# A change to a kernel

A Trainium2 kernel in Tile for eight cores. Each change is traced through the code before it is run; then its result is given, and at the end why.

## The inputs

From the reference program:

~~~python
kernel_name = 'mk_rec_standalone_d1_rec_r8_5ce131'
_drawn_inputs = setup_float32
def setup_float32(seed: int=0):
    np.random.seed(seed)
    _w = jnp.asarray
    def _rec_inputs():
        import jax
        import jax.numpy as jnp
        _rk = jax.random.key(0)
        r_inputs = -0.00171016 + 1.00035 * jax.random.normal(jax.random.fold_in(_rk, 1), (512, 40, 32), jnp.float32)
        return r_inputs
    r_inputs = _rec_inputs()
    def _L0_rec_setup():
        import jax, jax.numpy as jnp
        import numpy as np
        B, F0, K = (256, 40, 32)
        CIN_SIZE = [200, 200]
        def _cin(inputs, params):
            Bb, F0_, Kk = inputs.shape
            res = inputs
            outs = []
            for wq, wk, wv, cw in params:
                x0_wk = inputs * wk
                x0_wv = inputs * wv
                xi_wq = res * wq
                phi = jnp.einsum('bfk,bgk->bkfg', x0_wk, xi_wq)
                alpha = jax.nn.softmax(phi, axis=2)
                x = alpha * jnp.transpose(x0_wv, (0, 2, 1))[:, :, :, None]
                x = x.reshape(Bb, Kk, -1)
                out = jnp.einsum('bkc,cj->bjk', x, cw[0])
                outs.append(out)
                res = out
            cat = jnp.concatenate(outs, axis=1)
            return cat.sum(axis=-1)
        key = jax.random.key(0)
        ks = jax.random.split(key, 1 + 4 * len(CIN_SIZE))
        field_num = [F0] + CIN_SIZE
        d = {'inputs': jax.random.normal(ks[0], (B, F0, K), dtype=jnp.float32)}
        for i in range(len(CIN_SIZE)):
            d[f'wq{i}'] = jax.random.normal(ks[1 + 4 * i], (1, field_num[i], K), dtype=jnp.float32) * 0.05
            d[f'wk{i}'] = jax.random.normal(ks[2 + 4 * i], (1, F0, K), dtype=jnp.float32) * 0.05
            d[f'wv{i}'] = jax.random.normal(ks[3 + 4 * i], (1, F0, K), dtype=jnp.float32) * 0.05
            lim = (6.0 / (F0 * field_num[i] + field_num[i + 1])) ** 0.5
            d[f'cw{i}'] = jax.random.uniform(ks[4 + 4 * i], (1, F0 * field_num[i], field_num[i + 1]), minval=-lim, maxval=lim, dtype=jnp.float32)
        return d
    _L0_rec_all = _L0_rec_setup()
    _L0_rec_in = {k: v for k, v in _L0_rec_all.items() if k in ('wq0', 'wk0', 'wv0', 'cw0', 'wq1', 'wk1', 'wv1', 'cw1')}
    del _L0_rec_all
    return {'r_inputs': r_inputs, 'L0_rec_wq0': _L0_rec_in['wq0'], 'L0_rec_wk0': _L0_rec_in['wk0'], 'L0_rec_wv0': _L0_rec_in['wv0'], 'L0_rec_cw0': _L0_rec_in['cw0'], 'L0_rec_wq1': _L0_rec_in['wq1'], 'L0_rec_wk1': _L0_rec_in['wk1'], 'L0_rec_wv1': _L0_rec_in['wv1'], 'L0_rec_cw1': _L0_rec_in['cw1']}
def setup_float32(seed=0):
    import zlib
    import numpy as np
    out = dict(_drawn_inputs(seed))
    spreads = {}
    factors = {'L0_rec_wq0': 8.0, 'L0_rec_wk0': 8.0, 'L0_rec_wq1': 64.0, 'L0_rec_wk1': 64.0}
    for name, (base, spread) in spreads.items():
        noise = np.random.default_rng([zlib.crc32(name.encode()), seed]).standard_normal(out[name].shape)
        drawn = base * np.exp(spread * noise) if base else spread * noise
        out[name] = jnp.asarray(drawn.astype(out[name].dtype))
    for name, factor in factors.items():
        out[name] = (out[name] * factor).astype(out[name].dtype)
    return out
def setup_inputs():
    return {k: jnp.asarray(v).astype(jnp.bfloat16) for k, v in setup_float32(0).items()}
~~~

## The kernel

This version passes the check below. Parts that the changes do not touch are left out, as marked.

~~~python
import numpy as np
import concourse.bass as bass
import concourse.tile as tile
from concourse import mybir
BF = mybir.dt.bfloat16
F32 = mybir.dt.float32
AF = mybir.ActivationFunctionType
OP = mybir.AluOpType
AX = mybir.AxisListType
def input_shard_spec():
    return {"r_inputs": (("core_a", "core_b", "hbm"), None, None)}
def _consts():
    p = np.arange(128)
    kk = np.arange(16)
    c32 = np.arange(32)
    c16 = np.arange(16)
    cols = {}
    cols["I"] = np.eye(128)
    cols["mkk"] = np.repeat((p[:, None] % 16 == kk[None, :]), 10, axis=1)
    cols["mk16"] = (p[:, None] % 16 == kk[None, :])
    cols["m8"] = (np.arange(40)[None, :] % 8 == p[:, None] // 16)
    cols["SA"] = (p[:, None] % 32 == p[None, :] % 32)
# ... lines 23 to 49 left out
def kernel(tc, ins, outs):
# ... lines 51 to 53 left out
    V, S, T, G = nc.vector, nc.scalar, nc.tensor, nc.gpsimd
    Q = nc.sync
# ... lines 56 to 59 left out
    ftab_d = nc.inline_tensor(ftab, name="ftab")
    def v(t, off, *dims, p0=0, pn=None):
        base = t[:]
        ps, pc = base.ap[0]
        pn = pc - p0 if pn is None else pn
        return bass.AP(base.tensor, base.offset + p0 * ps + off, [[ps, pn]] + [list(q) for q in dims])
    def d(t, off, *dims):
        base = t[:]
        return bass.AP(base.tensor, base.offset + off, [list(q) for q in dims])
    with contextlib.ExitStack() as es:
        P = lambda name, bufs, **kw: es.enter_context(tc.tile_pool(name=name, bufs=bufs, **kw))
# ... lines 71 to 77 left out
        pb = P("pb", 1, space=bass.MemoryType.PSUM)
        def bankA():
            return pa.tile([128, 512], F32, name="pa")
        def bankB():
            return pb.tile([128, 512], F32, name="pb")
        def bankL2():
            return big.tile([128, 2, 512], F32, name="big")
        def bankL():
            t = big.tile([128, 2, 512], F32, name="big")
            return t[:, 0, :]
        S.preload_act_table_set("natural_log_exp_and_others")
        ct = cp.tile([128, ctab.shape[1]], BF, name="ct")
        ft = cp.tile([128, ftab.shape[1]], F32, name="ft")
        xn = cp.tile([80, 32, 32], BF, name="xn")
        wn = cp.tile([80, 5, 32], BF, name="wn")
        wqn = cp.tile([100, 2, 32], BF, name="wqn")
        NC1 = cn["SA"][0]
        NC2 = cn["Q0"][0]
        def C(n, p0=0, pn=128):
            o, w = cn[n]
            return ct[p0:p0 + pn, o:o + w]
        def CB(n, *dims):
            a = C(n)
            return bass.AP(a.tensor, a.offset, [list(a.ap[0])] + [list(q) for q in dims])
        def F(n, j=0, w=1):
            o, _ = fn[n]
            return ft[:, o + j:o + j + w]
        Q.dma_start(out=xn[:, 0:8, :], in_=d(x, 0, [32, 80], [2560, 8], [1, 32]))
        S.dma_start(out=wn[0:40, 0, :], in_=ins["L0_rec_wk0"][0, :, :])
        Q.dma_start(out=ct[:, 0:NC1], in_=ctab_d[:, 0:NC1])
        S.dma_start(out=wn[0:40, 1, :], in_=ins["L0_rec_wq0"][0, :, :])
        Q.dma_start(out=wn[0:40, 2, :], in_=ins["L0_rec_wv0"][0, :, :])
        S.dma_start(out=ft[:], in_=ftab_d[:])
        Q.dma_start(out=wn[40:80, 2, :], in_=ins["L0_rec_wv0"][0, :, :])
        S.dma_start(out=wn[0:40, 3, :], in_=ins["L0_rec_wk1"][0, :, :])
        Q.dma_start(out=ct[:, NC1:NC2], in_=ctab_d[:, NC1:NC2])
        S.dma_start(out=wqn[:], in_=d(ins["L0_rec_wq1"], 0, [32, 100], [3200, 2], [1, 32]))
        S.dma_start(out=wn[0:40, 4, :], in_=ins["L0_rec_wv1"][0, :, :])
        cw0a = cp.tile([128, 10, 200], BF, name="cw0a")
        cw0b = cp.tile([128, 3, 200], BF, name="cw0b")
        cw1a = cp.tile([128, 50, 200], BF, name="cw1a")
        cw1b = cp.tile([80, 20, 200], BF, name="cw1b")
        vsel = [cp.tile([128, 8, 192], BF, name=f"vsel{i}") for i in range(2)]
        dB = cp.tile([128, 32 * 160], BF, name="dB")
        qn = cp.tile([128, 32, 40], BF, name="qn")
        qbb = cp.tile([128, 32, 4, 8], BF, name="qbb")
        mine = cp.tile([128, 400], BF, name="mine")
# ... lines 125 to 131 left out
        Bd = dp.tile([8, 40, 200], BF, name="Bd")
        Vd = dp.tile([4, 4, 40, 128], BF, name="Vd")
        Wd = dp.tile([4, 4, 4, 4, 384], BF, name="Wd")
        Qd = [dp.tile([8, 128, 200], BF, name=f"Qd{h}") for h in range(4)]
        Rd = [dp.tile([128, 200], BF, name=f"Rd{q}") for q in range(16)]
        Xd = [dp.tile([16, 64, 200], BF, name=f"Xd{h}") for h in range(4)]
        def cwload(gate, gate2):
# ... lines 139 to 141 left out
            for fj in range(4):
                G.dma_start(out=v(cw0a, 0, [200, 10], [1, 200], p0=32 * fj, pn=32),
                            in_=d(cw0, fj * 80000, [200, 32], [8000, 10], [1, 200]))
            G.dma_start(out=xn[:, 8:32, :], in_=d(x, 16 * 1280, [32, 80], [2560, 24], [1, 32]))
            G.dma_start(out=d(Bd, 0, [200, 40], [8000, 8], [1, 200]), in_=d(cw0, 6400, [8000, 40], [200, 8], [1, 200]))
            for c in range(4):
                o, n = (0, 600) if c < 3 else (400, 200)
                G.dma_start(out=v(cw0b, o, [1, n], p0=32 * c, pn=32),
                            in_=d(Bd, C0[c] * 200 + o, [2000, 4], [8000, 8], [1, n]))
            Q.dma_start(out=ct[:, NC2:], in_=ctab_d[:, NC2:])
        wt = {}
        def weights(l):
            wd = hp.tile([40, 2, 2, 8, 16], BF, name="wd", bufs=1)
            V.tensor_copy(v(wd, 0, [128, 4], [16, 8], [1, 16]), v(wn, l * 96, [16, 4], [0, 8], [1, 16], pn=40))
            yield
            ws = bankB()
            for i in range(4):
                kh, b2 = divmod(i, 2)
# ... lines 160 to 165 left out
            if l == 0:
                wt["wks"] = cp.tile([128, 2, 40], F32, name="wks")
                wt["wq0s"] = cp.tile([128, 2, 2, 40], BF, name="wq0s")
            else:
                wt["wv1m"] = cp.tile([128, 2, 2, 2, 40], BF, name="wv1m")
# ... lines 171 to 177 left out
        def weights1():
            wqd = hp.tile([100, 2, 2, 16, 8], BF, name="wqd", tag="qq", bufs=2)
            V.tensor_copy(v(wqd, 0, [128, 4], [8, 16], [1, 8]), v(wqn, 0, [16, 4], [1, 16], [0, 8]))
            yield
            wqp = bankL()
            for gh in range(2):
                for kh in range(2):
# ... lines 185 to 187 left out
            wq1r = cp.tile([128, 400], BF, name="wq1r")
            V.tensor_copy(wq1r[:], wqp[:, 0:400])
            wt["wq1r"] = wq1r
        def run(g):
            for _ in g:
                pass
        st = {}
        NOSYNC = mybir.DependencyInfo(mybir.DependencyClass.NoSync, mybir.DependencyReason.DATA)
        def urgent(i):
            st["urgent"] = i
        def behind(i):
            if "urgent" in st:
                tc.add_manual_dep(i.ins, st["urgent"].ins.name, NOSYNC, reason="issued behind the step PE waits for")
        hi = tc.high_priority
        def vload(h0, n):
            for h in range(h0, h0 + n):
                vn = hp.tile([80, 2, 16, 8], BF, name="vn", bufs=2)
                V.tensor_tensor(v(vn, 0, [128, 2], [1, 8], [8, 16]), v(xn, h * 256, [16, 2], [32, 8], [1, 16]),
                                v(wn, 64, [16, 2], [0, 8], [1, 16]), OP.mult)
                Q.dma_start(out=d(Vd, h * 20480, [128, 80], [10240, 2], [1, 128]), in_=vn[:])
            for c in range(4):
                Q.dma_start(out=d(Wd, c * 24576 + h0 * 1536, [384, n * 4], [6144, 4], [1, 384]),
                            in_=d(Vd, h0 * 20480 + C0[c] * 128, [5120, n * 4], [1280, 4], [1, 384]))
        def vread(h):
            vxa = hp.tile([128, 4, 10, 128], BF, name="vxa", bufs=1)
            for i in range(4):
                Q.dma_start(out=v(vxa, i * 1280, [1, 1280]), in_=d(Vd, h * 20480 + i * 5120, [1280, 4], [0, 32], [1, 1280]))
            vxb = hp.tile([128, 4, 384], BF, name="vxb", bufs=1)
            Q.dma_start(out=v(vxb, 0, [1, 1536]), in_=d(Wd, h * 1536, [6144, 16], [0, 8], [1, 1536]))
            st["vx", h] = vxa, vxb
        def preheat(n):
            L = bankL2()
            for u in range(n):
                T.matmul(L[:, u % 2, 0:400], lhsT=C("I"), rhs=ct[:, 0:400], start=True, stop=True, skip_group_check=True)
        def prep(h, steady=False):
            first, second = h == 0, h == 1
            xd = hp.tile([80, 8, 2, 8, 16], BF, name="xd", tag="xd", bufs=1)
            with hi():
                (G if second else V).tensor_copy(v(xd, 0, [128, 16], [16, 8], [1, 16]), v(xn, h * 256, [16, 16], [0, 8], [1, 16]))
            yield 1
            xi = bankB() if steady else bankA()
            for g in range(8):
                for i in range(4):
# ... lines 231 to 233 left out
            xr = hp.tile([128, 32, 40], BF, name="xr", bufs=4)
            q0 = hp.tile([128, 32, 40], BF, name="q0", bufs=1)
            a0s = hp.tile([128, 8, 40], BF, name="a0s", bufs=1)
            a1d = hp.tile([128, 8, 40, 2], BF, name="a1d", bufs=4)
            def amake(l):
                tmp = hp.tile([128, 8, 40], F32, name="atmp", bufs=1)
                V.tensor_tensor(tmp[:], v(xi, 0, [40, 8], [1, 40]), v(wt["wks"], l * 40, [0, 8], [1, 40]), OP.mult)
                mx = hp.tile([128, 8], F32, name="amx", bufs=2)
                V.tensor_reduce(mx[:], tmp[:], AX.X, OP.max)
                if l == 0:
                    V.tensor_tensor(a0s[:], tmp[:], v(mx, 0, [1, 8], [0, 40]), OP.subtract)
                else:
                    V.tensor_tensor(a1d[:], v(tmp, 0, [40, 8], [1, 40], [0, 2]), v(mx, 0, [1, 8], [0, 40], [0, 2]), OP.subtract)
            def rep(u):
                L = big.tile([128, 2, 512], F32, name="big")
                for w in range(16):
                    g, i = divmod(u * 16 + w, 4)
                    kh, b2 = divmod(i, 2)
                    T.matmul(L[:, w // 8, w % 8 * 40:w % 8 * 40 + 40], lhsT=v(xd, (g * 2 + kh) * 128, [1, 128]),
                             rhs=C("I", 0, 80)[:, b2 * 40:b2 * 40 + 40], start=True, stop=True, skip_group_check=True)
                S.copy(v(xr, u * 640, [320, 2], [1, 320]), v(L, 0, [512, 2], [1, 320]))
            def qmake(u):
                V.tensor_tensor(v(q0, u * 640, [160, 4], [1, 160]), v(xr, u * 640, [160, 4], [1, 160]),
                                v(wt["wq0s"], 0, [0, 4], [1, 160]), OP.mult)
            def qpos(both=True):
                if both:
                    V.tensor_scalar(v(qn, 0, [1, 1280]), v(q0, 0, [1, 1280]), 0.0, None, OP.max)
                for fj in range(4):
                    V.tensor_scalar(v(qbb, fj * 8, [32, 32], [1, 8]), v(q0, 32, [40, 32], [1, 8]),
                                    F("mfj", fj), 0.0, OP.mult, OP.max)
            if first:
                rep(0)
                w0 = weights(0)
                next(w0)
                next(w0)
                rep(1)
                run(w0)
                amake(0)
                yield
# ... lines 273 to 293 left out
            else:
                yield 1
            ab = bankB()
            for i in range(4):
                for fj in range(4):
                    T.matmul(ab[32 * fj:32 * fj + 32, i * 80:i * 80 + 80], lhsT=C("I")[:, 32 * i:32 * i + 32],
                             rhs=v(a0s, fj * 10, [40, 8], [1, 10]), start=True, stop=True, skip_group_check=True)
            aB = hp.tile([128, 8, 4, 10], BF, name="aB", bufs=1)
# ... lines 302 to 304 left out
            st["e0", h] = (ep.tile([128, 4, 10, 128], BF, name="e0a", bufs=2), ep.tile([128, 4, 3, 128], BF, name="e0b", bufs=2))
            for hh in range(2):
                V.tensor_tensor(v(dB, hh * 2560, [160, 16], [10, 16], [1, 10]), v(aB, hh * 160, [10, 16], [0, 16], [1, 10]),
                                CB("mkk", [0, 16], [10, 16], [1, 10]), OP.mult)
                if first and hh == 0:
                    V.tensor_scalar(v(qn, 0, [1, 1280]), v(q0, 0, [1, 1280]), 0.0, None, OP.max)
            if first:
                qpos(False)
                preheat(8)
            yield 0
            if first or second:
                amake(1)
            st["p", h] = True
        def l0unit(h, hh, u):
            e0a, e0b = st["e0", h]
            L = big.tile([128, 2, 512], F32, name="big")
            if u < 4:
                i = u
                for j in range(2):
                    for w in range(2):
                        blk = (hh * 4 + j * 2 + w) * 4 + i
                        for fj in range(4):
                            T.matmul(v(L, j * 512 + w, [32, 10], [2, 16], p0=32 * fj, pn=32),
                                     lhsT=v(qn, blk * 40, [1, 32], p0=32 * fj, pn=32),
                                     rhs=v(dB, blk * 160, [1, 10], [10, 16], p0=32 * fj, pn=32),
                                     start=True, stop=True, skip_group_check=True)
                S.activation(v(e0a, i * 1280 + hh * 4, [2, 2], [8, 160], [1, 2]), v(L, 0, [512, 2], [2, 160], [1, 2]), AF.Exp)
            else:
                for i in range(4):
                    for g in range(4):
                        blk = (hh * 4 + g) * 4 + i
                        for c in range(4):
                            T.matmul(v(L, i * 256 + g, [64, 3], [4, 16], p0=32 * c, pn=32), lhsT=v(qbb, blk * 32, [1, 32]),
                                     rhs=v(dB, blk * 160 + C0[c], [1, 3], [10, 16]), start=True, stop=True, skip_group_check=True)
                S.activation(v(e0b, hh * 4, [384, 4], [8, 48], [1, 4]), v(L, 0, [256, 4], [4, 48], [1, 4]), AF.Exp)
        def l0rest(h, first=False):
            e0a, e0b = st["e0", h]
            vxa, vxb = st["vx", h]
            r0 = hp.tile([128, 2, 512], BF, name="r0", bufs=1)
            def normx(i):
                (G if i in PX else V).tensor_tensor(e0a[:, i], e0a[:, i], vxa[:, i], OP.mult)
            def norm(i):
                V.tensor_tensor(e0a[:, i], e0a[:, i], v(r0, i * 128, [0, 10], [1, 128]), OP.mult)
                if i not in PX:
                    normx(i)
            def normbx():
                (G if 4 in PX else V).tensor_tensor(e0b[:], e0b[:], v(vxb, 0, [384, 4], [1, 384]), OP.mult)
            def normb():
                V.tensor_tensor(e0b[:], e0b[:], v(r0, 512, [128, 4], [0, 3], [1, 128]), OP.mult)
                if 4 not in PX:
                    normbx()
            PX = () if first else ()
            def inv(sp, o, n):
                S.activation(v(sp, 0, [1, n]), v(sp, 0, [1, n]), AF.Ln)
                S.activation(v(r0, o, [1, n]), v(sp, 0, [1, n]), AF.Exp, scale=-1.0)
            def sumb(sp):
                for f in range(3):
                    T.matmul(v(sp, 0, [1, 512]), lhsT=C("SC" if f < 2 else "SB"), rhs=v(e0b, f * 128, [384, 4], [1, 128]),
                             start=(f == 0), stop=(f == 2), skip_group_check=True)
            o0 = hp.tile([128, 4, 200], BF, name="o0", bufs=1)
            qs = hp.tile([128, 4, 2, 200], BF, name="qs", bufs=1)
            Os = {}
            def contract(n0, n1):
                for nn in range(n0, n1):
                    i, n = divmod(nn, 13)
                    i2, w = divmod(i, 2)
                    if n == 0 and w == 0 and not first:
                        Os[i2] = bankB()
                    O, oo = Os[i2], w * 200
                    l, r = (e0a[:, i, n, :], cw0a[:, n, :]) if n < 10 else (e0b[:, i, n - 10, :], cw0b[:, n - 10, :])
                    T.matmul(v(O, oo, [1, 200]), lhsT=l, rhs=r, start=(n == 0), stop=(n == 12), skip_group_check=True)
                    if n == 12 and w == 1:
                        qq = hp.tile([128, 2, 200], BF, name="qq", bufs=2)
# ... lines 378 to 386 left out
                        Q.dma_start(out=d(Qd[h], i2 * 102400, [200, 128], [25600, 4], [1, 200]), in_=v(qs, i2 * 800, [200, 4], [1, 200]))
                        Q.dma_start(out=v(q1, 0, [1, 1600], p0=64 * i2, pn=64), in_=d(Qd[h], i2 * 102400, [1600, 64], [1, 1600]))
            def qsel(gp):
                L = bankL2()
                for g4 in range(4):
                    for i in range(4):
                        T.matmul(L[32 * i:32 * i + 32, g4 // 2, g4 % 2 * 200:g4 % 2 * 200 + 200], lhsT=C(f"Q{gp * 4 + g4}"),
                                 rhs=Os["q", i // 2][:, i % 2, :], start=True, stop=True, skip_group_check=True)
                S.activation(v(q1, gp * 800, [400, 2], [1, 400]), v(L, 0, [512, 2], [1, 400]), AF.Relu)
            st["q1", h] = q1 = hp.tile([128, 8, 200], BF, name="q1")
            if first:
                def total(i, bank):
                    sp = bank()
                    for f in range(10):
                        T.matmul(sp[:, 0:128], lhsT=C("SA"), rhs=e0a[:, i, f, :], start=(f == 0), stop=(f == 9))
                    if i in PX:
                        normx(i)
                    inv(sp, i * 128, 128)
# ... lines 405 to 409 left out
                l0unit(0, 1, 1)
                total(0, bankB)
                norm(0)
                l0unit(0, 0, 4)
# ... lines 414 to 416 left out
                l0unit(0, 1, 2)
                sp = bankB()
                sumb(sp)
                if 4 in PX:
# ... lines 421 to 426 left out
                norm(2)
                total(3, bankB)
                norm(3)
                Os[0], Os[1] = bankL(), bankB()
                preheat(3)
                contract(0, 26)
# ... lines 433 to 438 left out
            else:
                wq1r = wt["wq1r"]
                sp = bankB()
                for f in range(10):
                    T.matmul(sp[:], lhsT=C("SA"), rhs=v(e0a, f * 128, [1280, 4], [1, 128]), start=(f == 0), stop=(f == 9))
# ... lines 444 to 451 left out
                yield 1
                sp = bankL()
                sumb(sp)
                inv(sp, 512, 512)
# ... lines 456 to 481 left out
                yield 1
            pp = bankB()
            for i in range(4):
                T.matmul(pp[32 * h:32 * h + 16, 0:200], lhsT=C(f"sb{i % 2}"), rhs=o0[:, i, :], start=(i == 0), stop=(i == 3))
            with hi():
                V.tensor_copy(mine[32 * h:32 * h + 16, 0:200], pp[32 * h:32 * h + 16, 0:200])
        def l1pre(q):
            h, ql = divmod(q, 4)
            a1d, xr = st["a1d", h], st["xr", h]
            d1 = qp.tile([128, 2, 40, 16], BF, name="d1")
            G.tensor_tensor(v(d1, 0, [16, 80], [2, 8], [1, 2]), v(a1d, ql * 160, [2, 80], [0, 8], [1, 2]),
                            CB("mk16", [0, 80], [2, 8], [1, 2]), OP.mult)
            st["d1", q] = d1
            st["e1", q] = ep.tile([128, 2, 4, 5, 200], BF, name="e1", bufs=3)
        def l1pair(q, n, gs=None):
            h, ql = divmod(q, 4)
            q1, d1, e1 = st["q1", h], st["d1", q], st["e1", q]
            def lmm(o, g, i, f5):
                T.matmul(o, lhsT=v(d1, g * 640 + f5 * 128, [1, 128], p0=32 * i, pn=32),
                         rhs=v(q1, (ql * 2 + g) * 200, [1, 200], p0=32 * i, pn=32), start=True, stop=True, skip_group_check=True)
            Ls = [bankL2() for _ in range(2)]
            for f in range(2 if gs is None else 1):
                for i in range(4):
                    g, f5 = (n // 2, n % 2 * 2 + f) if n < 4 else (f if gs is None else gs, 4)
                    lmm(Ls[i // 2][:, i % 2, f * 200:f * 200 + 200], g, i, f5)
            for j in range(2):
                if n < 4:
                    S.activation(v(e1, n // 2 * 4000 + j * 2000 + n % 2 * 400, [1000, 2], [1, 400]),
                                 v(Ls[j], 0, [512, 2], [1, 400]), AF.Exp)
                elif gs is None:
                    S.activation(v(e1, j * 2000 + 800, [1000, 2], [4000, 2], [1, 200]),
                                 v(Ls[j], 0, [512, 2], [200, 2], [1, 200]), AF.Exp)
                else:
                    S.activation(v(e1, gs * 4000 + j * 2000 + 800, [1000, 2], [1, 200]),
                                 v(Ls[j], 0, [512, 2], [1, 200]), AF.Exp)
        def tailS(g):
            e1 = st["e1", 15]
            sp = bankL()
            for f5 in range(5):
                for b2 in range(2):
                    for t in (2 * g, 2 * g + 1):
                        T.matmul(sp[32 * t:32 * t + 32, 0:200], lhsT=C(f"dK{b2}"),
                                 rhs=v(e1, (t * 2 + b2) * 1000 + f5 * 200, [1, 200]),
                                 start=(f5 == 0 and b2 == 0), stop=(f5 == 4 and b2 == 1), skip_group_check=True)
            st["tsp", g] = sp
        def tailr(sp, g, key):
            lo, n = (0, 128) if g is None else (64 * g, 64)
            S.activation(sp[lo:lo + n, 0:200], sp[lo:lo + n, 0:200], AF.Ln)
            if key not in st:
                st[key] = qp.tile([128, 200], BF, name="r1"), qp.tile([128, 8, 200], BF, name="rr")
            S.activation(st[key][0][lo:lo + n, :], sp[lo:lo + n, 0:200], AF.Exp, scale=-1.0)
        def tailR(g, key):
            r1, rr = st[key]
            L = bankL2()
            for b in range(4):
                T.matmul(L[:, b // 2, b % 2 * 200:b % 2 * 200 + 200], lhsT=C(f"R{b}", 64 * g, 64), rhs=r1[64 * g:64 * g + 64, :],
                         start=True, stop=True, skip_group_check=True)
            S.copy(v(rr, g * 800, [400, 2], [1, 400]), v(L, 0, [512, 2], [1, 400]))
        def tailN(g):
            e1, rr = st["e1", 15], st["t", 15][1]
            for t in (2 * g, 2 * g + 1):
                V.tensor_tensor(v(e1, t * 2000, [1000, 2], [200, 5], [1, 200]), v(e1, t * 2000, [1000, 2], [200, 5], [1, 200]),
                                v(rr, t * 400, [200, 2], [0, 5], [1, 200]), OP.mult)
        def tailK(g):
            e1, vs = st["e1", 15], vsel[1]
            kp = bankL()
            for kh in range(2):
                for b in (2 * g, 2 * g + 1):
                    blk = b // 2 * 4 + kh * 2 + b % 2
                    for j in range(2):
                        for f5 in range(5):
                            o = j * 160 + b * 40 + f5 * 8
                            T.matmul(kp[0:100, o:o + 8], lhsT=v(e1, blk * 1000 + f5 * 200 + j, [2, 100]),
                                     rhs=v(vs, blk * 192 + f5 * 40, [1, 8]), start=(kh == 0 and b == 2 * g and j == 0 and f5 == 0), stop=(kh == 1),
                                     skip_group_check=True)
            with hi():
                (S.copy if g == 0 else V.tensor_copy)(v(st["xT"], 12 + 2 * g, [640, 2], [1, 2], [16, 40], pn=100),
                                                      v(kp, 80 * g, [160, 2], [40, 2], [1, 40], pn=100))
        def turn(xs):
            tp = bankL()
            for j in range(2):
                T.matmul(tp[0:100, j * 160:j * 160 + 128], lhsT=v(xs, j, [2, 100]), rhs=C("I"),
                         start=True, stop=True, skip_group_check=True)
                T.matmul(tp[0:100, j * 160 + 128:j * 160 + 160], lhsT=v(xs, 200 + j, [2, 100]), rhs=CB("I", [32, 4], [1, 8]),
                         start=True, stop=True, skip_group_check=True)
            for j in range(2):
                S.copy(v(st["xT"], j * 640 + 8, [1, 4], [16, 32], pn=100), v(tp, j * 160, [32, 4], [1, 32], pn=100))
            S.copy(v(st["xT"], 512 + 8, [640, 2], [1, 4], [16, 8], pn=100), v(tp, 128, [160, 2], [8, 4], [1, 8], pn=100))
        def l1S(q, f5s):
            e1 = st["e1", q]
            if 0 in f5s:
                st["sp", q] = pa.tile([128, 512], F32, name="pa")
            sp = st["sp", q]
            for f5 in f5s:
                for b2 in range(2):
                    for t in range(4):
                        T.matmul(sp[32 * t:32 * t + 32, 0:200], lhsT=C(f"dK{b2}"),
                                 rhs=v(e1, (t * 2 + b2) * 1000 + f5 * 200, [1, 200]),
                                 start=(f5 == 0 and b2 == 0), stop=(f5 == 4 and b2 == 1), skip_group_check=True)
        def l1r(q):
            sp = st["sp", q]
            S.activation(sp[:, 0:200], sp[:, 0:200], AF.Ln)
            r1 = qp.tile([128, 200], BF, name="r1")
            S.activation(r1[:], sp[:, 0:200], AF.Exp, scale=-1.0)
            Q.dma_start(out=d(Rd[q], 0, [200, 8], [1600, 16], [1, 200]), in_=r1[:])
            rr = qp.tile([128, 8, 200], BF, name="rr")
            Q.dma_start(out=v(rr, 0, [1, 1600]), in_=d(Rd[q], 0, [0, 8], [1600, 16], [1, 1600]))
            st["rr", q] = rr
        def l1norm(q):
            h, ql = divmod(q, 4)
            e1, rr, vs = st["e1", q], st["rr", q], vsel[q % 2]
            V.tensor_tensor(v(vs, 0, [192, 8], [40, 5], [1, 8]), v(st["xr", h], ql * 320, [40, 8], [8, 5], [1, 8]),
                            v(wt["wv1m"], 0, [40, 8], [8, 5], [1, 8]), OP.mult)
            for t in range(4):
                i = (G if t == 3 else V).tensor_tensor(
                    v(e1, t * 2000, [1000, 2], [200, 5], [1, 200]), v(e1, t * 2000, [1000, 2], [200, 5], [1, 200]),
                    v(rr, t * 400, [200, 2], [0, 5], [1, 200]), OP.mult)
                if t < 3:
                    behind(i)
        def l1k(q, f5s=range(5)):
            h, ql = divmod(q, 4)
            e1, vs = st["e1", q], vsel[q % 2]
            if 0 in f5s:
                st["kp"] = pa.tile([128, 512], F32, name="pa")
            kp = st["kp"]
            for f5 in f5s:
                o = 200 if f5 == 4 else 0
                for kh in range(2):
                    for b in range(4):
                        blk = b // 2 * 4 + kh * 2 + b % 2
                        T.matmul(kp[32 * b:32 * b + 32, o:o + 200], lhsT=v(vs, blk * 192 + (160 if f5 == 4 else f5 * 32), [1, 32]),
                                 rhs=v(e1, blk * 1000 + f5 * 200, [1, 200]),
                                 start=(f5 in (0, 4) and kh == 0), stop=(f5 >= 3 and kh == 1), skip_group_check=True)
            if 4 not in f5s:
                return
            xs = qp.tile([128, 2, 200], BF, name="xs")
            with hi():
                urgent(V.tensor_copy(xs[:], kp[:, 0:400].rearrange("p (a b) -> p a b", a=2)))
            if q == 14:
                st["xs"] = xs
                return
            for a in range(2):
                Q.dma_start(out=d(Xd[h], ql * 4 * 12800 + a * 6400, [12800, 4], [1, 6400]), in_=xs[:, a, :])
        def finload(h, nb):
            xa = hp.tile([128, 16, 50], BF, name="xa", bufs=2)
            xb = hp.tile([80, 16, 20], BF, name="xb", bufs=2)
            Q.dma_start(out=v(xa, 0, [50, nb], [1, 50]), in_=d(Xd[h], 0, [50, 128], [12800, nb], [1, 50]))
            Q.dma_start(out=v(xb, 0, [20, nb], [1, 20]), in_=d(Xd[h], 6400, [20, 80], [12800, nb], [1, 20]))
            return xa, xb
        def fin(h):
            if h < 3:
                xa, xb = st["xa2"] if h == 2 else finload(h, 16)
                for _ in range(4):
                    yield 0
                yield 1
            else:
                xa, xb = st["xa"]
            fp = bankB()
            for i in range(4):
                T.matmul(fp[32 * i:32 * i + 32, 0:200], lhsT=C("Z"), rhs=cw1a[:, 0, :], start=True, stop=False, skip_group_check=True)
            seq = [[("a", c) for c in range(50) if c % 4 == i] + [("b", c) for c in range(20) if c % 4 == i] for i in range(4)]
            nb = 16
            if h == 3:
                nb = 8
                for i in range(4):
                    seq[i] += [("c", c) for c in range(80) if c % 4 == i]
            for n in range(max(len(s) for s in seq)):
                for i in range(4):
                    if n >= len(seq[i]):
                        continue
                    ty, c = seq[i][n]
                    if ty == "a":
                        lhsT, rhs, m = v(xa, c, [50, nb]), cw1a[:, c, :], nb
                    elif ty == "b":
                        lhsT, rhs, m = v(xb, c, [20, nb]), cw1b[:, c, :], nb
                    else:
                        r, j = divmod(c, 2)
                        lhsT, rhs, m = v(st["xT"], j * 640 + r * 16, [1, 16], pn=100), v(w3[r // 12], (r % 12) * 400 + j * 200, [1, 200], pn=100), 16
                    T.matmul(fp[32 * i:32 * i + m, 0:200], lhsT=lhsT, rhs=rhs, start=False, stop=(n == len(seq[i]) - 1),
                             skip_group_check=True)
                if n in (6, 12) or (h == 3 and n == 17):
                    yield 1
            yield 0
            fs = hp.tile([128, 200], F32, name="fs", bufs=1)
            with hi():
                urgent(V.tensor_copy(fs[:], fp[:, 0:200]))
            if h == 2:
                st["f2"] = True
            if h < 3:
                yield 0
                yield 1
            f2 = bankB()
            o = (0, 32, 32, 0)[h]
            T.matmul(f2[o:o + 16, 0:200], lhsT=F("sC", 0, 16), rhs=fs[:], start=True, stop=True)
            with hi():
                V.tensor_copy(mine[o:o + 16, 200:400] if h < 2 else mine2[o:o + 16, :], f2[o:o + 16, 0:200])
        B = []
        WAIT = 3
        MARGIN = 8
        def warm(n=2):
            t = bankB()
            for _ in range(n):
                T.matmul(t[:, 0:400], lhsT=C("I"), rhs=ct[:, 0:400], start=True, stop=True)
        pend = {"w": 1, "n": 0, "slot": 0}
        NPREP, NREST = 6, 22
        def bstep(light=False, w=True):
            while B:
                if light and pend["w"]:
                    return
                try:
                    pend["w"] = next(B[0])
                    pend["n"] += 1
                    return
                except StopIteration:
                    B.pop(0)
                    pend["w"] = 1
            if not light and w:
                warm()
        def late():
            for h in range(1, 4):
                if ("r", h) not in st:
                    todo = NREST - st.get(("n", h), 0)
                    if ("p", h) not in st:
                        todo += NPREP
                    if ("u", h) not in st:
                        todo += 6
                    return todo - (20 * h - MARGIN - pend["slot"])
            return -99
        def units(h):
            return [(h, hh, u) for hh in range(2) for u in range(5)]
        def rest(h):
            st["n", h] = 0
            for w in l0rest(h):
                st["n", h] += 1
                yield w
        E = mybir.EngineType
        with tc.manual_schedule(engines={E.PE, E.Activation, E.DVE}):
            g0, g1 = prep(0), prep(1)
            next(g0)
            next(g0)
            vload(0, 1)
            w1, w2 = weights1(), weights(1)
            next(w2)
            next(w1)
            vread(0)
            cwload(wt["wks"][:, 0, 0:1], st["vx", 0][0][:, 0, 0, 0:1])
            next(g0)
            r0g = l0rest(0, True)
            next(w2)
            next(w1)
            next(r0g)
            run(w2)
            run(w1)
            run(g0)
            next(r0g)
            next(g1)
            l1pre(0)
            next(r0g)
            next(g1)
            next(r0g)
            next(g1)
            next(r0g)
            next(g1)
            run(g1)
            vload(1, 3)
            vread(1)
            run(r0g)
        r1g = rest(1)
        def after(h, g, load=False):
            if load:
                vread(h)
            while ("u", h) not in st:
                yield 0
            yield from g
        def loadw():
            for n in range(5):
                G.tensor_copy(cw1a[:, n * 10, 0:1], st["d1", n + 1][:, 0, 0, 0:1])
                G.dma_start(out=v(cw1a, n * 2000, [1, 2000]), in_=d(cw1, n * 2000, [10000, 128], [1, 2000]))
                yield
            G.tensor_copy(cw1b[:, 0, 0:1], st["d1", 6][0:80, 0, 0, 0:1])
            G.dma_start(out=v(cw1b, 0, [1, 4000]), in_=d(cw1, 32 * 40000, [4000, 80], [1, 4000]))
        lw = loadw()
        w3 = []
        def loadc(q):
            def load(n, r0, nr):
                t, r = w3[n], 12 * n + r0
                G.dma_start(out=v(t, r0 * 400, [400, nr], [1, 400], pn=100), in_=d(cw1, r * 40000, [400, 100], [40000, nr], [1, 400]))
            if q in (10, 12):
                w3.append(ep.tile([128, 4, 10, 128], BF, name="e0a", bufs=2))
            elif q == 13:
                w3.append(dB)
            elif q == 14:
                w3.append(hp.tile([128, 4, 2, 200], BF, name="qs", bufs=1))
                st["xT"] = hp.tile([128, 32, 40], BF, name="xT", tag="q0", bufs=1)
            for n, r0, nr in {10: [(0, 0, 8)], 11: [(0, 8, 4)], 12: [(1, 0, 10)], 13: [(1, 10, 2), (2, 0, 8)],
                              14: [(2, 8, 4), (3, 0, 4)]}[q]:
                G.tensor_copy(v(w3[n], r0 * 400, [1, 1], pn=100), st["rr", q - 1][0:100, 0, 0:1])
                load(n, r0, nr)
            if q == 14:
                G.memset(st["xT"][:], 0.0)
        mine2 = cp.tile([48, 200], BF, name="mine2")
        G.memset(mine2[:], 0.0)
        B.extend([after(1, prep(2, steady=True)), r1g, after(2, prep(3, steady=True)), after(2, rest(2), True), after(3, rest(3), True)])
        B.extend([fin(0), fin(1)])
        us = []
        with tc.manual_schedule(engines={mybir.EngineType.PE, mybir.EngineType.Activation}):
            for q in range(15):
                while q % 4 == 0 and q and ("r", q // 4) not in st:
                    bstep()
                if q:
                    l1pre(q)
                if 1 <= q < 7:
                    next(lw, None)
                for s in range(5):
                    l1pair(q, s)
                    if s == 0 and q > 0:
                        l1S(q - 1, range(2))
                        if q > 1:
                            l1norm(q - 2)
                        bstep(("r", 3) in st)
                    elif s == 1 and q > 0:
                        l1S(q - 1, range(2, 5))
                        l1r(q - 1)
                        if q >= 10:
                            loadc(q)
                        bstep(late() < 0)
                    elif s == 3 and q > 1:
                        l1k(q - 2, range(3))
                        bstep(late() < 0)
                    elif s == 4 and q > 1:
                        l1k(q - 2, range(3, 5))
                        bstep(late() < 0 and ("r", 3) not in st)
                    else:
                        bstep()
                        if late() > 0:
                            bstep()
                    pend["slot"] += 1
                    if us:
                        for _ in range(2):
                            hu = us[0][0]
                            l0unit(*us.pop(0))
                            if not us:
                                st["u", hu] = True
                            elif len(us) % 2:
                                bstep()
                    for h in (1, 2, 3):
                        if ("p", h) in st and ("u0", h) not in st and not us:
                            st["p", h] += 1 if h > 1 else 2
                            if st["p", h] > WAIT:
                                st["u0", h] = True
                                us = units(h)
                    if (q, s) == (13, 4):
                        B.append(fin(2))
                        st["xa2"] = finload(2, 16)
            l1pre(15)
            l1pair(15, 0)
            l1S(14, range(5))
            tailr(st["sp", 14], None, ("t", 14))
            st["rr", 14] = st["t", 14][1]
            l1norm(13)
            bstep()
            l1pair(15, 1)
            tailR(0, ("t", 14))
            tailR(1, ("t", 14))
            l1norm(14)
            bstep()
            l1pair(15, 4, 0)
            bstep()
            l1pair(15, 2)
            tailS(0)
            tailr(st["tsp", 0], 0, ("t", 15))
            l1pair(15, 3)
            l1k(13)
            st["xa"] = finload(3, 8)
            tailR(0, ("t", 15))
            bstep()
            l1pair(15, 4, 1)
            V.tensor_tensor(v(vsel[1], 0, [192, 8], [40, 5], [1, 8]), v(st["xr", 3], 3 * 320, [40, 8], [8, 5], [1, 8]),
                            v(wt["wv1m"], 0, [40, 8], [8, 5], [1, 8]), OP.mult)
            tailN(0)
            tailS(1)
            tailr(st["tsp", 1], 1, ("t", 15))
            l1k(14)
            tailR(1, ("t", 15))
            turn(st["xs"])
            tailN(1)
            tailK(0)
            f3 = fin(3)
            while B:
                bstep(False, False)
            for _ in range(3):
                next(f3)
            tailK(1)
            run(f3)
        every2 = hp.tile([48, 8, 200], BF, name="every2", tag="xd", bufs=1)
        every = hp.tile([128, 8, 400], BF, name="every", tag="vxa", bufs=1)
        with tc.collective(replica_groups=[list(range(8))], shared_outs=[every[:]], sems=1) as cc:
            (recv,) = cc.sems
            cc.remote_dma_broadcast_einops(every[:], mine[:], remote_sem=recv, repeat="R p f -> S p R f")
            cc.wait_inc(recv, 16, acquire=[every[:]])
        with tc.collective(replica_groups=[list(range(8))], shared_outs=[every2[:]], sems=1) as cc:
            (recv,) = cc.sems
            cc.remote_dma_broadcast_einops(every2[:], mine2[:], remote_sem=recv, repeat="R p f -> S p R f")
            cc.wait_inc(recv, 16, acquire=[every2[:]])
        for h in range(4):
            n = 400 if h < 2 else 200
            Q.dma_start(out=d(out, h * 16 * 400, [400, 16], [64 * 400, 8], [1, n]),
                        in_=v(every, 0, [400, 8], [1, n], p0=32 * h, pn=16))
        for h, o, eng in ((2, 32, S), (3, 0, Q)):
            eng.dma_start(out=d(out, h * 16 * 400 + 200, [400, 16], [64 * 400, 8], [1, 200]), in_=every2[o:o + 16])
~~~

## The check

Each version is built for the chip and then run in the instruction-level simulator with its race detector on. The run must end, and the outputs must be finite and agree with the reference within bounds. A version can fail by a data race, a semaphore race, a deadlock, NaN or inf, wrong values, a read of memory that it has not written, or a refusal by the build. The simulator fills memory that was never written with NaN and refuses most reads of bytes that still belong to an earlier tile. Tile gives a tile its slot at its first write; tiles of one tag take their slots in the order in which the code first writes them, while other ready work may be reordered; a deadlock over slots is found when the kernel is built.

## Change 1, to the kernel above

~~~diff
--- before.py
+++ after.py
@@ -557,16 +557,18 @@
             with hi():
                 (S.copy if g == 0 else V.tensor_copy)(v(st["xT"], 12 + 2 * g, [640, 2], [1, 2], [16, 40], pn=100),
                                                       v(kp, 80 * g, [160, 2], [40, 2], [1, 40], pn=100))
-        def turn(xs):
-            tp = bankL()
+        def turn(q, bank):
+            xs, o = st["xs", q], (q - 12) * 4
+            tp = bank()
             for j in range(2):
                 T.matmul(tp[0:100, j * 160:j * 160 + 128], lhsT=v(xs, j, [2, 100]), rhs=C("I"),
                          start=True, stop=True, skip_group_check=True)
                 T.matmul(tp[0:100, j * 160 + 128:j * 160 + 160], lhsT=v(xs, 200 + j, [2, 100]), rhs=CB("I", [32, 4], [1, 8]),
                          start=True, stop=True, skip_group_check=True)
+            cpy = S.copy if q == 14 else V.tensor_copy
             for j in range(2):
-                S.copy(v(st["xT"], j * 640 + 8, [1, 4], [16, 32], pn=100), v(tp, j * 160, [32, 4], [1, 32], pn=100))
-            S.copy(v(st["xT"], 512 + 8, [640, 2], [1, 4], [16, 8], pn=100), v(tp, 128, [160, 2], [8, 4], [1, 8], pn=100))
+                cpy(v(st["xT"], j * 640 + o, [1, 4], [16, 32], pn=100), v(tp, j * 160, [32, 4], [1, 32], pn=100))
+            cpy(v(st["xT"], 512 + o, [640, 2], [1, 4], [16, 8], pn=100), v(tp, 128, [160, 2], [8, 4], [1, 8], pn=100))
         def l1S(q, f5s):
             e1 = st["e1", q]
             if 0 in f5s:
@@ -617,8 +619,8 @@
             xs = qp.tile([128, 2, 200], BF, name="xs")
             with hi():
                 urgent(V.tensor_copy(xs[:], kp[:, 0:400].rearrange("p (a b) -> p a b", a=2)))
-            if q == 14:
-                st["xs"] = xs
+            if h == 3:
+                st["xs", q] = xs
                 return
             for a in range(2):
                 Q.dma_start(out=d(Xd[h], ql * 4 * 12800 + a * 6400, [12800, 4], [1, 6400]), in_=xs[:, a, :])
@@ -630,36 +632,30 @@
             return xa, xb
         def fin(h):
             if h < 3:
-                xa, xb = st["xa2"] if h == 2 else finload(h, 16)
-                for _ in range(4):
-                    yield 0
-                yield 1
-            else:
-                xa, xb = st["xa"]
+                xa, xb = st["xa", h]
+                yield 0
+                yield 1
             fp = bankB()
             for i in range(4):
                 T.matmul(fp[32 * i:32 * i + 32, 0:200], lhsT=C("Z"), rhs=cw1a[:, 0, :], start=True, stop=False, skip_group_check=True)
             seq = [[("a", c) for c in range(50) if c % 4 == i] + [("b", c) for c in range(20) if c % 4 == i] for i in range(4)]
-            nb = 16
             if h == 3:
-                nb = 8
-                for i in range(4):
-                    seq[i] += [("c", c) for c in range(80) if c % 4 == i]
+                seq = [[("c", c) for c in range(80) if c % 4 == i] for i in range(4)]
             for n in range(max(len(s) for s in seq)):
                 for i in range(4):
                     if n >= len(seq[i]):
                         continue
                     ty, c = seq[i][n]
                     if ty == "a":
-                        lhsT, rhs, m = v(xa, c, [50, nb]), cw1a[:, c, :], nb
+                        lhsT, rhs, m = v(xa, c, [50, 16]), cw1a[:, c, :], 16
                     elif ty == "b":
-                        lhsT, rhs, m = v(xb, c, [20, nb]), cw1b[:, c, :], nb
+                        lhsT, rhs, m = v(xb, c, [20, 16]), cw1b[:, c, :], 16
                     else:
                         r, j = divmod(c, 2)
                         lhsT, rhs, m = v(st["xT"], j * 640 + r * 16, [1, 16], pn=100), v(w3[r // 12], (r % 12) * 400 + j * 200, [1, 200], pn=100), 16
                     T.matmul(fp[32 * i:32 * i + m, 0:200], lhsT=lhsT, rhs=rhs, start=False, stop=(n == len(seq[i]) - 1),
                              skip_group_check=True)
-                if n in (6, 12) or (h == 3 and n == 17):
+                if n in (6, 12) and h < 3:
                     yield 1
             yield 0
             fs = hp.tile([128, 200], F32, name="fs", bufs=1)
@@ -777,8 +773,6 @@
                               14: [(2, 8, 4), (3, 0, 4)]}[q]:
                 G.tensor_copy(v(w3[n], r0 * 400, [1, 1], pn=100), st["rr", q - 1][0:100, 0, 0:1])
                 load(n, r0, nr)
-            if q == 14:
-                G.memset(st["xT"][:], 0.0)
         mine2 = cp.tile([48, 200], BF, name="mine2")
         G.memset(mine2[:], 0.0)
         B.extend([after(1, prep(2, steady=True)), r1g, after(2, prep(3, steady=True)), after(2, rest(2), True), after(3, rest(3), True)])
@@ -832,13 +826,16 @@
                                 us = units(h)
                     if (q, s) == (13, 4):
                         B.append(fin(2))
-                        st["xa2"] = finload(2, 16)
+                        st["xa", 2] = finload(2, 16)
+                    if (q, s) in ((10, 0), (10, 1)):
+                        st["xa", s] = finload(s, 16)
             l1pre(15)
             l1pair(15, 0)
             l1S(14, range(5))
             tailr(st["sp", 14], None, ("t", 14))
             st["rr", 14] = st["t", 14][1]
             l1norm(13)
+            turn(12, bankL)
             bstep()
             l1pair(15, 1)
             tailR(0, ("t", 14))
@@ -852,10 +849,10 @@
             tailr(st["tsp", 0], 0, ("t", 15))
             l1pair(15, 3)
             l1k(13)
-            st["xa"] = finload(3, 8)
             tailR(0, ("t", 15))
             bstep()
             l1pair(15, 4, 1)
+            turn(13, bankL)
             V.tensor_tensor(v(vsel[1], 0, [192, 8], [40, 5], [1, 8]), v(st["xr", 3], 3 * 320, [40, 8], [8, 5], [1, 8]),
                             v(wt["wv1m"], 0, [40, 8], [8, 5], [1, 8]), OP.mult)
             tailN(0)
@@ -863,16 +860,13 @@
             tailr(st["tsp", 1], 1, ("t", 15))
             l1k(14)
             tailR(1, ("t", 15))
-            turn(st["xs"])
+            turn(14, bankL)
             tailN(1)
             tailK(0)
-            f3 = fin(3)
             while B:
                 bstep(False, False)
-            for _ in range(3):
-                next(f3)
             tailK(1)
-            run(f3)
+            run(fin(3))
         every2 = hp.tile([48, 8, 200], BF, name="every2", tag="xd", bufs=1)
         every = hp.tile([128, 8, 400], BF, name="every", tag="vxa", bufs=1)
         with tc.collective(replica_groups=[list(range(8))], shared_outs=[every[:]], sems=1) as cc:
~~~

### Trace

1. The diff, in order.
 - `turn(q, bank)` reads `st["xs", q]`, writes `xT` columns starting at `(q-12)*4`, and copies on V for q 12 and 13 and on S for q 14.
 - `l1k` keeps `xs` for all of h 3 instead of only q 14.
 - `fin` takes `st["xa", h]` for h<3, yields fewer times first, and for h 3 has a `seq` of only "c" terms with no inner yields.
 - `loadc(14)` loses the memset of `xT`.
 - `finload(0)` and `finload(1)` move to (10,0) and (10,1); `finload(2)` stores under a new key; `finload(3, 8)` goes.
 - `turn(12)` follows `l1norm(13)`, `turn(13)` follows `l1pair(15, 4, 1)`, `turn(14)` stays, and `fin(3)` runs whole after `tailK(1)`.

2. Without the memset, is every byte of `xT` that is read also written? `fin(3)` reads `v(st["xT"], j * 640 + r * 16, [1, 16], pn=100)` for r 0..39, j 0..1. `turn(12)` has o=0: for each j, `[1, 4], [16, 32]` at `j*640+0` covers r 0..31, columns 0..3. Its third copy starts at 512 = 32*16, with `[640, 2], [1, 4], [16, 8]`, so r 32..39 for both j. `turn(13)` gives columns 4..7 and `turn(14)` gives 8..11. `tailK(0)` writes 12..13 and `tailK(1)` 14..15, each with `[16, 40]`. All 16 columns, 40 rows, two halves and 100 partitions are covered before `run(fin(3))`. Partitions 100..127 are never read.

3. Is the source `tp` complete? Per j the first matmul writes columns j*160..j*160+127 and the second j*160+128..j*160+159, on partitions 0:100. The copies read `[32, 4], [1, 32]` and `[8, 4], [1, 8]` in exactly those ranges. The span is 320 fp32, within one 2 KiB bank. Nothing unwritten is read.

4. Are the values the same as the route through `Xd[3]`? `xs` partition 32*b+r, half a, element 2p+j is field row r+32*a of output row ql*4+b. The old DMA put partitions 32*b.. at row `ql*4+b`, with a=1 at offset 6400 = 32*200. The new column is o+b = (q-12)*4+b, the same row. The weights `w3` hold `cw1` row r at `[400, 100]`, partition p, j*200: entry 2p+j. `loadc` fills 8+4, 10+2, 8+4 and 4 rows, 40 in all. The "c" terms, which in the old kernel had zeros in columns 0..7, now carry all 16 rows, and the "a"/"b" terms for h 3 go together. No row is counted twice or dropped.

5. `fin(3)` accumulation: the Z matmul with start=True writes 32 rows at each 32*i, then 80 terms split into four lists of 20, start=False. Each list is in its own quadrant, where the Trainium skill's PSUM page says bits are cleared per bank × quadrant, so the four groups do not disturb each other. Stop falls at n=19. Then `sC` sums the rows as before.

6. Who writes `st["xs", 12]`, 13 and 14 before use? `l1k(12, range(3, 5))` runs at q 14, s 4 and sets it (h = 3). `turn(12)` comes after. `l1k(13)` precedes `turn(13)`, and `l1k(14)` precedes `turn(14)`. The `qp` depth is in omitted lines. Even with one slot, xs12 is last read by `turn(12)`, before `l1k(13)`; xs13 by `turn(13)`, before `l1k(14)`. No PE instruction waits on a slot freed only later on PE.

7. `xT` now gets its slot at the V copy of `turn(12)` rather than at the memset. Its tag is "q0", whose previous holder is the `q0` of `prep(3)`, long finished since r 3 is required before q 12. The V copies depend only on `tp` and that slot. DVE is not manually ordered in this block (engines PE and Activation), so they can be scheduled when ready and free `big` for `l1pair(15, 1)`. No cycle appears. For `turn(14)` the S copies follow its matmuls in code, and they need nothing later.

8. Engine legality: V reads one PSUM operand and writes bf16 to SBUF. Writes from V and S to `xT` are to disjoint columns, and Tile orders what overlaps. Legal.

9. Can `fin(0)` run before `st["xa", 0]` exists? That would be a KeyError. `fin(0)` follows five entries of `B`. `after(1, prep(2))` spins until unit set 1 is done: `st["p", 1]` goes 1, 3, 5, so units start at slot 2 and end at slot 6. By the code's constants, prep(2) then takes 6 steps, about slots 7..9. The rest(1) of 22 steps starts near slot 10 at six per five slots plus up to five from units(2), reaching about slot 20, where the `while` forces it. Then prep(3) takes 6 and rest(2) 22: slots 20..24, then 25..39 with units(3), so about slot 39 or 40. By the same constants, the rest(3) of 22 steps at six per five slots would end near slot 58. The key is set at slot 50, for h 1 at slot 51. The yields in `l0rest` and `prep` are partly left out; the count leans on `NPREP, NREST = 6, 22`.

10. Is the DRAM data there at those times? `l1k(3)` finishes at q 5 and `l1k(7)` at q 9, s 4, both before (10,0). `l1k(11)` ends at (13,4), before `finload(2)`. `B.append(fin(2))` stands one line before the key is set, with no step between. Tile tracks the DRAM tiles.

11. Slots of `xa`/`xb`, bufs=2: xa0, xa1 and xa2 are first written in that order. xa2 waits for the readers of xa0 in `fin(0)`. If `fin(0)` is emitted after slot 69, only that SP DMA stalls; PE reaches `fin(0)` before `fin(2)`, so nothing on PE ahead of it needs xa2. No cycle. The 4th load is gone, and with it any wait for xa3.

12. `Xd[3]` is now never touched. `Rd[15]` was already without any access: `l1r` is called with q-1 up to 13. An untouched DRAM tile leaves no read of unwritten bytes.

13. Banks held open: `fin` keeps `fp` from `pb` across yields. `turn` takes `bankL`, so there is no clash with `pb`. `fin(3)` opens `fp` after `while B` has drained, so `f2` of h 2 is copied out independently. `tailK(1)` still precedes the only reader of columns 14..15.

14. Weighing: column coverage, ordering and slots close. The riskiest new access is `xa, xb = st["xa", h]` in `fin(0)`, closed by `if (q, s) in ((10, 0), (10, 1))` against the pacing of step 9. Next is the unzeroed `xT`, closed by `o = (q - 12) * 4` with the three `turn` calls. The forecast is a pass.

Verdict before the run: it passes the check (chance of passing: 88 in 100).

### Result

The version passed the check.

## Why change 1 passed

A near version deadlocked:

~~~text
concourse.bass_interp.DeadlockException: Deadlock detected!
Tile pb_4935 (needed by I-4936, InstMatmult from kernel.py::564) is waiting for a slot of tag 'pb' (without tag= or offset=, a tile's tag is its name) of pool 'pb' (bufs=1); all of that tag's slots are held by pb_4837.
If the tiles on a line above must be live at the same time, raise bufs= for their tag or give some of them another tag.
Core 0, ins I-4937, InstMatmult from kernel.py::566 deadlocked waiting for instruction I-4936, InstMatmult from kernel.py::564 to start in instruction I-4937
[cut]
~~~

From that version to this one:

~~~diff
--- before.py
+++ after.py
@@ -836,5 +836,5 @@
             st["rr", 14] = st["t", 14][1]
             l1norm(13)
-            turn(12, bankB)
+            turn(12, bankL)
             bstep()
             l1pair(15, 1)
@@ -853,5 +853,5 @@
             bstep()
             l1pair(15, 4, 1)
-            turn(13, bankB)
+            turn(13, bankL)
             V.tensor_tensor(v(vsel[1], 0, [192, 8], [40, 5], [1, 8]), v(st["xr", 3], 3 * 320, [40, 8], [8, 5], [1, 8]),
                             v(wt["wv1m"], 0, [40, 8], [8, 5], [1, 8]), OP.mult)
~~~

It could most easily have broken at the PSUM slot that `turn` takes. Pool `pb` has one slot (`pb = P("pb", 1, ...)`). `fin` takes it with `fp = bankB()` and keeps it across its `yield`s, until `V.tensor_copy(fs[:], fp[:, 0:200])`.

`turn(12, ...)` and `turn(13, ...)` stand between `bstep()` calls, so a generator in `B` can be suspended with that slot held. PE is in the `manual_schedule` engine list, so its order is the code's. A second `bankB()` tile there puts its matmul ahead of the holder's remaining PE work, which alone can free the slot.

The near version's message shows this: `pb_4935`, needed by an `InstMatmult`, waits while all slots "are held by pb_4837", and a following matmul waits behind it. The two differing lines are the only ones that hand `turn` `bankB`. By the line numbers of the first diff's hunk, lines 564 and 566 are the two matmuls of `turn`. The message does not say which of the two calls it is, or what the holder is; likely these are `turn(12, bankB)` and the `fp` of a suspended `fin`.

`turn(12, bankL)` and `turn(13, bankL)` take tag `big` instead, whose tiles in `l1pair`, `turn` and the `tail` functions are filled and copied out without a `bstep()` between. The rule comes from the code's pool size and the message.

On a chip. No chip run of this version is shown, and a pass in the simulator leaves that open.

The trace in hindsight. The forecast was right. Step 13 decided it: "`fin` keeps `fp` from `pb` across yields. `turn` takes `bankL`, so there is no clash". It was one line, while step 14 named `st["xa", h]` as the riskiest access.

Step 9 is right at "units start at slot 2 and end at slot 6". `st["p", 1]` starts as True, that is 1, so it goes 3, then 5 > `WAIT`; `us` is set at the end of slot 1, and ten units at two per slot run in slots 2 to 6. That count therefore stands; its later slots rest on left-out yields of `prep` and `l0rest`. The pass settles that `st["xa", 0]` existed in time.

Step 7 "long finished" also leans on left-out lines.

To carry over. When a change puts a new PSUM tile into a manually ordered PE stream between steps of suspended generators, check whether one of them still holds the only slot of that tile's tag and needs later PE work to free it.
